# Tail of the second product: paired ACT splits over two groups, transposed tiles kept in the idle `passing` buffers, and a longer DVE lead

A Trainium2 kernel in raw Bass, reviewed for correctness before it was run.

## The reference

~~~python
import numpy as np
import jax
import jax.numpy as jnp
def _softmax(x, axis=-1):
    return jax.nn.softmax(x, axis=axis)
def _gelu(x):
    return jax.nn.gelu(x, approximate=True)
def _silu(x):
    return jax.nn.silu(x)
def _sigmoid(x):
    return jax.nn.sigmoid(x)
def _layernorm(x, axis=-1, eps=1e-05):
    m = jnp.mean(x, axis=axis, keepdims=True)
    v = jnp.var(x, axis=axis, keepdims=True)
    return (x - m) / jnp.sqrt(v + eps)
def _scatter_add(tgt, idx, src, axis=0):
    return tgt.at[idx].add(src)
def _segment_sum(src, seg, n):
    return jax.ops.segment_sum(src, seg, n)
kernel_name = 'mk_adj_resnorm_d1_adj_r2_a5696c'
def setup_inputs(seed: int=0):
    np.random.seed(seed)
    _w = jnp.asarray
    def _rec_inputs():
        import jax
        import jax.numpy as jnp
        _gk = jax.random.key(seed)
        x = -0.0005207 + 1.001 * jax.random.normal(jax.random.fold_in(_gk, 1), (4096, 128), jnp.float32)
        _a = jax.random.bernoulli(jax.random.fold_in(_gk, 2), 0.000488281, (4096, 4096))
        _a = jnp.logical_or(_a, jnp.swapaxes(_a, -1, -2))
        _a = jnp.logical_or(_a, jnp.eye(4096, dtype=bool))
        _af = _a.astype(jnp.float32)
        _af = _af * jax.random.uniform(jax.random.fold_in(_gk, 3), (4096, 4096), jnp.float32, 0.05, 5.41998)
        adj = _af
        return (x, adj)
    x, adj = _rec_inputs()
    def _L0_gnn_setup():
        import jax, jax.numpy as jnp
        import numpy as np
        N = 4096
        C = 128
        key = jax.random.key(seed)
        k1, k2, k3 = jax.random.split(key, 3)
        x = jax.random.normal(k1, (N, C), dtype=jnp.float32)
        evals = jax.random.uniform(k2, (N,), dtype=jnp.float32)
        evecs = jax.random.normal(k3, (N, N), dtype=jnp.float32)
        t = jnp.ones((1,), dtype=jnp.float32)
        return {'x': x, 'evals': evals, 'evecs': evecs, 't': t}
    _L0_gnn_all = _L0_gnn_setup()
    _L0_gnn_in = {k: v for k, v in _L0_gnn_all.items() if k in ('evals', 't')}
    del _L0_gnn_all
    return {'x': x, 'adj': adj, 'L0_gnn_evals': _L0_gnn_in['evals'], 'L0_gnn_t': _L0_gnn_in['t']}
def reference(x, adj, L0_gnn_evals, L0_gnn_t):
    import jax
    import jax.numpy as jnp
    def _L0_gnn_ref(x, evals, evecs, t):
        import jax, jax.numpy as jnp
        import numpy as np
        N = 4096
        C = 128
        t_eff = jnp.clip(t[0], 1e-08, None)
        x_spec = jnp.einsum('nk,nc->kc', evecs, x)
        coefs = jnp.exp(-evals * t_eff)[:, None]
        out = jnp.einsum('nk,kc->nc', evecs, coefs * x_spec)
        return out
    x = _layernorm(x + _L0_gnn_ref(x, L0_gnn_evals, adj, L0_gnn_t), axis=-1)
    return x
_drawn_inputs = setup_inputs
def setup_inputs(seed=0):
    import zlib
    import numpy as np
    out = dict(_drawn_inputs(seed))
    spreads = {}
    factors = {}
    for name, (base, spread) in spreads.items():
        noise = np.random.default_rng([zlib.crc32(name.encode()), seed]).standard_normal(out[name].shape)
        drawn = base * np.exp(spread * noise) if base else spread * noise
        out[name] = jnp.asarray(drawn.astype(out[name].dtype))
    for name, factor in factors.items():
        out[name] = (out[name] * factor).astype(out[name].dtype)
    return out
~~~

## The kernel before

This version passed the check below.

~~~python
from contextlib import ExitStack
import concourse.bass as bass
from concourse import mybir
F32 = mybir.dt.float32
F32R = mybir.dt.float32r
ALU = mybir.AluOpType
ACT = mybir.ActivationFunctionType
P = 128
Q = 32
W = 512
U = W // P
BUFFERS = 4
KEPT = 8
PASSING = 2
TURN = 16
EPS = 1e-5
T_MIN = 1e-8
def heat_layernorm(nc: bass.Bass, x: bass.AP, adj: bass.AP, evals: bass.AP, t: bass.AP, out: bass.AP):
    N, C = x.shape
    G = N // W
    B = N // W
    GROUPS = B * G
    TILES = GROUPS * U
    LAG = G + 1
    KT = N // P
    TURNS = (GROUPS - LAG) // TURN
    TT = TURN * U
    LEAD = LAG * U
    TAIL = TILES - LEAD
    assert C == P and N % W == 0 and TURN == 2 * G == 2 * KEPT and B % 2 == 0 and LAG % 2 == 1
    def rows(a, g):
        if g % 2 == 0:
            return a.rearrange("(g p u) c -> g p u c", p=P, u=U)[g]
        return a.rearrange("(g u p) c -> g p u c", p=P, u=U)[g]
    adj_by_quadrant = adj.rearrange("(g m r) k -> g r m k", r=Q, m=W // Q)
    with ExitStack() as ctx:
        def sb(name, shape, dt=F32):
            return ctx.enter_context(nc.sbuf_tensor(name, shape, dt))
        def sem(name):
            return ctx.enter_context(nc.semaphore(name))
        kept = sb("kept", [P, KEPT, U, W])
        passing = sb("passing", [P, PASSING, U, W])
        again = sb("again", [P, PASSING, W // Q, P])
        turned = sb("turned", [P, U, W])
        x_hi = sb("x_hi", [P, G, U, C], F32R)
        x_lo = sb("x_lo", [P, G, U, C], F32R)
        acc = sb("acc", [P, G, W])
        a_hi = sb("a_hi", [P, BUFFERS, W], F32R)
        a_lo = sb("a_lo", [P, BUFFERS, W], F32R)
        at_hi = sb("at_hi", [P, BUFFERS, W], F32R)
        at_lo = sb("at_lo", [P, BUFFERS, W], F32R)
        y_sb = sb("y_sb", [P, 2, W])
        s_hi = sb("s_hi", [P, 2, 2, U, C], F32R)
        s_lo = sb("s_lo", [P, 2, 2, U, C], F32R)
        ident = sb("ident", [P, P])
        evals_sb = sb("evals_sb", [KT, 2, P])
        t_sb = sb("t_sb", [KT, 1])
        neg_t = sb("neg_t", [KT, 1])
        coef_rows = sb("coef_rows", [KT, 2, P])
        coef = sb("coef", [P, 2, KT])
        eps_sb = sb("eps_sb", [P, 1])
        stats = sb("stats", [P, U, 6])
        mean_var = sb("mean_var", [P, 2, U, 2])
        std = sb("std", [P, 2, U])
        rstd = sb("rstd", [P, 2, U])
        shift = sb("shift", [P, 2, U])
        y_ps = ctx.enter_context(nc.psum_tensor("y_ps", [P, 2, W], F32))
        o_ps = ctx.enter_context(nc.psum_tensor("o_ps", [P, 2, W], F32))
        at_ps = ctx.enter_context(nc.psum_tensor("at_ps", [P, U, W], F32))
        x_loaded = [sem(f"x_loaded{g}") for g in range(G)]
        kept_loaded = [sem(f"kept_loaded{k}") for k in range(KEPT)]
        passing_loaded = [sem(f"passing_loaded{k}") for k in range(PASSING)]
        again_loaded = [sem(f"again_loaded{k}") for k in range(PASSING)]
        spectrum_loaded = sem("spectrum_loaded")
        out_stored = sem("out_stored")
        ident_zeroed = sem("ident_zeroed")
        ident_ready = sem("ident_ready")
        t_ready = sem("t_ready")
        eps_ready = sem("eps_ready")
        coef_rows_ready = sem("coef_rows_ready")
        coef_transposed = sem("coef_transposed")
        coef_ready = sem("coef_ready")
        x_hi_ready = sem("x_hi_ready")
        x_lo_ready = sem("x_lo_ready")
        x_transposed = sem("x_transposed")
        a_hi_ready = sem("a_hi_ready")
        a_lo_ready_dve = sem("a_lo_ready_dve")
        a_lo_ready_pool = sem("a_lo_ready_pool")
        first_done = sem("first_done")
        at_transposed = sem("at_transposed")
        at_turned = sem("at_turned")
        at_hi_ready = sem("at_hi_ready")
        at_lo_ready_dve = sem("at_lo_ready_dve")
        at_lo_ready_pool = sem("at_lo_ready_pool")
        second_done = sem("second_done")
        acc_written = sem("acc_written")
        y_copied = sem("y_copied")
        y_transposed = sem("y_transposed")
        s_scaled = sem("s_scaled")
        s_hi_ready = sem("s_hi_ready")
        s_ready = sem("s_ready")
        rows_transposed = sem("rows_transposed")
        stats_ready = sem("stats_ready")
        mean_var_ready = sem("mean_var_ready")
        std_ready = sem("std_ready")
        rstd_ready = sem("rstd_ready")
        shift_ready = sem("shift_ready")
        rows_ready = sem("rows_ready")
        def adj_tile(n):
            i = n // U
            return kept[:, i // 2 % KEPT, n % U] if i % 2 == 0 else passing[:, i // 2 % PASSING, n % U]
        def own(m):
            return m // U // 2 * U + m % U + 1
        def odd(m):
            return m // U % 2 == 1
        def on_pool(m):
            return m >= TAIL and odd(m)
        def pool_count(m):
            return sum(on_pool(k) for k in range(TAIL, m + 1))
        def at_tile(m):
            return turned[:, m % U] if on_pool(m) else at_ps[:, m % U]
        def at_hi_tile(m):
            return (a_hi if m >= TAIL and (m - TAIL) // BUFFERS % 2 == 0 else at_hi)[:, m % BUFFERS]
        def at_lo_tile(m):
            return (a_lo if m >= TAIL and (m - TAIL) // BUFFERS % 2 == 0 else at_lo)[:, m % BUFFERS]
        def finished(i):
            return i - LAG - 1 - (GROUPS - G)
        def s_made(i):
            return [(i // G - 1, i % G)] if i % G < 2 and G <= i <= GROUPS + 1 else []
        out_rows = [kept[:, 0:2].rearrange("p k u w -> p (k u) w")[:, g] for g in range(G)]
        block = ctx.enter_context(nc.Block())
        @block.sync
        def _(sp):
            def load_kept(i, turn=0):
                sp.dma_start(kept[:, i // 2 % KEPT], rows(adj, i % G)[:, :, bass.ts(turn * 2 + i // G, W)]
                             ).then_inc(kept_loaded[i // 2 % KEPT], 16)
            def load_passing(i, turn=0):
                sp.dma_start(passing[:, i // 2 % PASSING], rows(adj, i % G)[:, :, bass.ts(turn * 2 + i // G, W)]
                             ).then_inc(passing_loaded[i // 2 % PASSING], 16)
            def load_again(j, turn=0):
                for b in range(U):
                    columns = bass.ds(turn * (2 * W) + (j // G * W + b * P), P)
                    sp.dma_start(again[b * Q:(b + 1) * Q, j // 2 % PASSING], adj_by_quadrant[j % G, :, :, columns]
                                 ).then_inc(again_loaded[j // 2 % PASSING], 16)
            def step(i, turn=0):
                j = i - LAG
                if i % 2 == 1:
                    if 0 <= j and i + 7 < GROUPS:
                        sp.wait_ge(at_transposed, turn * (TT // 2) + own(j * U + U - 1))
                        load_kept(i + 7, turn)
                    if i + 4 < GROUPS:
                        sp.wait_ge(first_done, turn * TT + (i + 1) * U)
                        load_passing(i + 4, turn)
                elif 0 <= j and j + 4 < GROUPS:
                    sp.wait_ge(at_turned, turn * (TT // 2) + own(j * U + U - 1))
                    load_again(j + 4, turn)
            for i in range(LAG + 6):
                if i < G:
                    sp.dma_start(acc[:, i].rearrange("p (u c) -> p u c", u=U), rows(x, i)).then_inc(x_loaded[i], 16)
                if i % 2 == 0:
                    load_kept(i)
                elif i < 4:
                    load_passing(i)
                elif i <= LAG + 2:
                    step(i - 4)
                if i == LAG + 1:
                    load_again(1)
                if i == LAG + 3:
                    load_again(3)
            with sp.Fori(0, TURNS) as turn:
                for i in range(LAG, LAG + TURN):
                    step(i, turn)
            for i in range(LAG + TURNS * TURN, GROUPS + LAG):
                step(i)
            for g in range(G):
                sp.wait_ge(rows_ready, U * (g + 1))
                sp.dma_start(rows(out, g), out_rows[g].rearrange("p (u c) -> p u c", u=U)).then_inc(out_stored, 16)
            sp.wait_ge(out_stored, 16 * G)
        @block.gpsimd
        def _(pool):
            pool.memset(ident[:], 0.0).then_inc(ident_zeroed, 1)
            pool.wait_ge(ident_zeroed, 1)
            pool.affine_select(out=ident[:], in_=ident[:], compare_op=ALU.not_equal, fill=1.0, base=0,
                               pattern=[[-1, P]], channel_multiplier=1).then_inc(ident_ready, 1)
            pool.dma_start(evals_sb[:, 0], evals.rearrange("(k p) -> k p", p=P)).then_inc(spectrum_loaded, 16)
            for b in range(B):
                pool.dma_start(evals_sb[b * U:(b + 1) * U, 1].rearrange("k (b c) -> k b c", c=Q),
                              evals[b * W:(b + 1) * W].rearrange("(b k c) -> k b c", k=U, c=Q)
                              ).then_inc(spectrum_loaded, 16)
            pool.dma_start(t_sb[:], t.rearrange("(a b) -> a b", a=1).to_broadcast([KT, 1])).then_inc(spectrum_loaded, 16)
            def split_low(n, turn=0):
                pool.wait_ge(a_hi_ready, turn * TT + (n + 1))
                pool.tensor_tensor(a_lo[:, n % BUFFERS], adj_tile(n), a_hi[:, n % BUFFERS].bitcast(F32),
                                   ALU.subtract).then_inc(a_lo_ready_pool, 1)
            with pool.Fori(0, TURNS) as turn:
                for n in range(LEAD, LEAD + TT):
                    split_low(n, turn)
            for n in range(LEAD + TURNS * TT, TILES):
                split_low(n)
            for m in range(TAIL, TILES):
                if on_pool(m):
                    pool.wait_ge(at_hi_ready, m + 1)
                    pool.tensor_tensor(at_lo_tile(m), turned[:, m % U], at_hi_tile(m).bitcast(F32),
                                       ALU.subtract).then_inc(at_lo_ready_pool, 1)
        @block.scalar
        def _(act):
            def split_high(n, turn=0):
                i = n // U
                if n % U == 0 and i % 2 == 0:
                    act.wait_ge(kept_loaded[i // 2 % KEPT], turn * 16 + 16 * (i // 2 // KEPT + 1))
                if n % U == 0 and i % 2 == 1:
                    act.wait_ge(passing_loaded[i // 2 % PASSING],
                                turn * (16 * TURN // 2 // PASSING) + 16 * (i // 2 // PASSING + 1))
                if n >= BUFFERS:
                    act.wait_ge(first_done, turn * TT + (n + 1 - BUFFERS))
                act.activation(a_hi[:, n % BUFFERS], adj_tile(n), ACT.Copy).then_inc(a_hi_ready, 1)
            def split_high_transposed(m, turn=0):
                if odd(m):
                    act.wait_ge(at_turned, turn * (TT // 2) + own(m))
                    act.wait_ge(second_done, turn * TT + (m + 1 - (2 * BUFFERS if m >= TAIL else BUFFERS)))
                else:
                    act.wait_ge(at_transposed, turn * (TT // 2) + own(m))
                if TAIL <= m < TAIL + BUFFERS:
                    act.wait_ge(first_done, m + 1 - TAIL + TILES - BUFFERS)
                act.activation(at_hi_tile(m), at_tile(m), ACT.Copy).then_inc(at_hi_ready, 1)
            def copy_y(b, turn=0):
                act.wait_ge(first_done, turn * TT + G * U * (b + 1))
                if b >= 1:
                    act.wait_ge(s_ready, turn * 4 + 2 * b)
                act.activation(y_sb[:, 0], y_ps[:, b % 2], ACT.Copy).then_inc(y_copied, 1)
                act.activation(y_sb[:, 1].rearrange("p (k b c) -> p k b c", k=U, c=Q),
                               y_ps[:, b % 2].rearrange("p (b k c) -> p k b c", k=U, c=Q), ACT.Copy).then_inc(y_copied, 1)
            def split_s_high(b, order, turn=0):
                act.wait_ge(s_scaled, turn * 4 + (2 * b + order + 1))
                if b >= 2:
                    act.wait_ge(second_done, turn * TT + G * U * (b - 1))
                act.activation(s_hi[:, b % 2, order], y_sb[:, order].rearrange("p (u c) -> p u c", u=U), ACT.Copy).then_inc(s_hi_ready, 1)
            def deviation(g):
                act.wait_ge(mean_var_ready, g + 1)
                if g >= 2:
                    act.wait_ge(rstd_ready, g - 1)
                act.activation(std[:, g % 2], mean_var[:, g % 2, :, 1], ACT.Sqrt, bias=eps_sb[:]).then_inc(std_ready, 1)
            def normalise(g, u):
                act.wait_ge(shift_ready, g + 1)
                act.activation(out_rows[g][:, u * C:(u + 1) * C], y_ps[:, g % 2, u * C:(u + 1) * C], ACT.Identity,
                               scale=rstd[:, g % 2, u:u + 1], bias=shift[:, g % 2, u:u + 1]).then_inc(rows_ready, 1)
            def step(i, turn=0):
                j = i - LAG
                for u in range(U):
                    if i < GROUPS:
                        split_high(i * U + u, turn)
                    for b, order in s_made(i):
                        if order == 0 and u == 2:
                            copy_y(b, turn)
                    if j >= 0:
                        split_high_transposed(j * U + u, turn)
                    for b, order in s_made(i - 1):
                        if u == 1:
                            split_s_high(b, order, turn)
                    if u == 1 and finished(i) >= 1:
                        deviation(finished(i) - 1)
                    if u == 3 and finished(i) >= 1:
                        normalise(finished(i) - 1, 0)
                    if u < 3 and finished(i) >= 2:
                        normalise(finished(i) - 2, u + 1)
            for g in range(G):
                act.wait_ge(x_loaded[g], 16)
                act.activation(x_hi[:, g], acc[:, g].rearrange("p (u c) -> p u c", u=U), ACT.Copy).then_inc(x_hi_ready, 1)
                step(g)
                act.wait_ge(x_transposed, g + 1)
                act.wait_ge(x_lo_ready, g + 1)
                act.activation(acc[:, g], at_ps[:, g % U], ACT.Copy).then_inc(acc_written, 1)
            act.wait_ge(spectrum_loaded, 16 * (B + 2))
            act.wait_ge(t_ready, 1)
            act.activation(coef_rows[:], evals_sb[:], ACT.Exp, scale=neg_t[:]).then_inc(coef_rows_ready, 1)
            step(G)
            with act.Fori(0, TURNS) as turn:
                for i in range(LAG, LAG + TURN):
                    step(i, turn)
            act.wait_ge(eps_ready, 1)
            for i in range(LAG + TURNS * TURN, GROUPS + LAG):
                step(i)
            for u in range(1, U):
                normalise(G - 3, u)
            for g in (G - 2, G - 1):
                deviation(g)
                for u in range(U):
                    normalise(g, u)
        @block.vector
        def _(dve):
            dve.memset(eps_sb[:], EPS).then_inc(eps_ready, 1)
            def split_low(n):
                dve.wait_ge(a_hi_ready, n + 1)
                dve.tensor_tensor(a_lo[:, n % BUFFERS], adj_tile(n), a_hi[:, n % BUFFERS].bitcast(F32),
                                  ALU.subtract).then_inc(a_lo_ready_dve, 1)
            def turn_tile(m, turn=0):
                j = m // U
                if m % U == 0:
                    dve.wait_ge(again_loaded[j // 2 % PASSING],
                                turn * (16 * U * TURN // 2 // PASSING) + 16 * U * (j // 2 // PASSING + 1))
                if not on_pool(m):
                    dve.wait_ge(at_lo_ready_dve, turn * TT + (m - U + 1 - pool_count(m - U)))
                k = m % U
                dve.transpose(at_tile(m).rearrange("p (m r) -> p m r", r=Q),
                              again[:, j // 2 % PASSING, :, k * Q:(k + 1) * Q]).then_inc(at_turned, 1)
            def split_low_transposed(m, turn=0):
                dve.wait_ge(at_hi_ready, turn * TT + (m + 1))
                dve.tensor_tensor(at_lo_tile(m), at_tile(m),
                                  at_hi_tile(m).bitcast(F32), ALU.subtract).then_inc(at_lo_ready_dve, 1)
            def accumulate(j, turn=0):
                dve.wait_ge(second_done, turn * TT + U * (j + 1))
                dve.tensor_tensor(acc[:, j % G], o_ps[:, j % 2], acc[:, j % G], ALU.add).then_inc(acc_written, 1)
            def scale_s(b, order, turn=0):
                dve.wait_ge(y_transposed, turn * 4 + (2 * b + order + 1))
                c = coef[:, order, bass.ds(turn * (2 * U) + b * U, U)].unsqueeze(2).to_broadcast([P, U, C])
                dve.tensor_tensor(y_sb[:, order].rearrange("p (u c) -> p u c", u=U),
                                  y_ps[:, b % 2].rearrange("p (u c) -> p u c", u=U), c, ALU.mult).then_inc(s_scaled, 1)
            def split_s_low(b, order, turn=0):
                dve.wait_ge(s_hi_ready, turn * 4 + (2 * b + order + 1))
                dve.tensor_tensor(s_lo[:, b % 2, order], y_sb[:, order].rearrange("p (u c) -> p u c", u=U),
                                  s_hi[:, b % 2, order].bitcast(F32), ALU.subtract).then_inc(s_ready, 1)
            def statistics(g):
                dve.wait_ge(rows_transposed, g + 1)
                for u in range(U):
                    dve.bn_stats(stats[:, u], y_ps[:, g % 2, u * C:(u + 1) * C]).then_inc(stats_ready, 1)
                dve.wait_ge(stats_ready, U * (g + 1))
                if g >= 2:
                    dve.wait_ge(std_ready, g - 1)
                for u in range(U):
                    last = dve.bn_aggr(mean_var[:, g % 2, u], stats[:, u])
                last.then_inc(mean_var_ready, 1)
            def shift_and_scale(g):
                dve.wait_ge(std_ready, g + 1)
                if g >= 2:
                    dve.wait_ge(rows_ready, U * (g - 1))
                dve.reciprocal(rstd[:, g % 2], std[:, g % 2]).then_inc(rstd_ready, 1)
                dve.wait_ge(rstd_ready, g + 1)
                dve.scalar_tensor_tensor(shift[:, g % 2], mean_var[:, g % 2, :, 0], -1.0, rstd[:, g % 2],
                                         ALU.mult, ALU.mult).then_inc(shift_ready, 1)
            def tile_step(i, u, turn=0):
                j = i - LAG
                m = j * U + u
                for b, order in s_made(i):
                    if u == 3:
                        scale_s(b, order, turn)
                for b, order in s_made(i - 1):
                    if u == 0:
                        split_s_low(b, order, turn)
                if u == 0 and finished(i) >= 1:
                    shift_and_scale(finished(i) - 1)
                if u == 3 and finished(i) >= 0:
                    statistics(finished(i))
                if j >= 0 and m + 2 < TILES and not on_pool(m + 2):
                    split_low_transposed(m + 2, turn)
                if j >= 0 and m + 4 < TILES and odd(m + 4):
                    turn_tile(m + 4, turn)
            def step(i, turn=0):
                for u in range(1, U):
                    tile_step(i, u, turn)
                tile_step(i + 1, 0, turn)
                if i >= LAG:
                    accumulate(i - LAG, turn)
            for g in range(G):
                dve.wait_ge(x_hi_ready, g + 1)
                dve.tensor_tensor(x_lo[:, g], acc[:, g].rearrange("p (u c) -> p u c", u=U),
                                  x_hi[:, g].bitcast(F32), ALU.subtract).then_inc(x_lo_ready, 1)
                for n in range(g * U, (g + 1) * U):
                    split_low(n)
            dve.wait_ge(spectrum_loaded, 16 * (B + 2))
            dve.tensor_scalar(neg_t[:], t_sb[:], T_MIN, -1.0, ALU.max, ALU.mult).then_inc(t_ready, 1)
            for n in range(G * U, LEAD):
                split_low(n)
            dve.wait_ge(coef_transposed, 1)
            dve.tensor_copy(coef[:].rearrange("p o k -> p (o k)"), o_ps[:, 0, 0:2 * KT]).then_inc(coef_ready, 1)
            dve.wait_ge(coef_ready, 1)
            for u in range(U):
                tile_step(G, u)
            split_low_transposed(0)
            split_low_transposed(1)
            tile_step(LAG, 0)
            with dve.Fori(0, TURNS) as turn:
                for i in range(LAG, LAG + TURN):
                    step(i, turn)
            for i in range(LAG + TURNS * TURN, GROUPS + LAG):
                step(i)
            statistics(G - 1)
            shift_and_scale(G - 1)
        @block.tensor
        def _(pe):
            pe.wait_ge(ident_ready, 1)
            def transpose_tiles(m):
                for u in range(U):
                    last = pe.transpose(at_ps[:, m % U, u * P:(u + 1) * P],
                                        kept[:, m // U // 2 % KEPT, u, m % U * P:(m % U + 1) * P], ident[:])
                last.then_inc(at_transposed, 1)
            def first_product(n, turn=0):
                i, y = n // U, y_ps[:, n // U // G % 2]
                g, u = i % G, n % U
                first, end = g == 0 and u == 0, g == G - 1 and u == U - 1
                hi, lo = a_hi[:, n % BUFFERS], a_lo[:, n % BUFFERS]
                pe.wait_ge(a_hi_ready, turn * TT + (n + 1))
                if first and i // G >= 2:
                    pe.wait_ge(s_scaled, turn * 4 + 2 * (i // G - 1))
                pe.matmul(y, x_hi[:, g, u], hi, start=first, stop=False)
                pe.matmul(y, x_lo[:, g, u], hi, start=False, stop=False)
                if n < LEAD:
                    pe.wait_ge(a_lo_ready_dve, n + 1)
                else:
                    pe.wait_ge(a_lo_ready_pool, turn * TT + (n + 1 - LEAD))
                pe.matmul(y, x_hi[:, g, u], lo, start=False, stop=end).then_inc(first_done, 1)
            def second_product(m, turn=0):
                j, k, o = m // U, m % U, o_ps[:, m // U % 2]
                s_h, s_l = s_hi[:, j // G % 2, j % 2, k], s_lo[:, j // G % 2, j % 2, k]
                hi, lo = at_hi_tile(m), at_lo_tile(m)
                if k == 0:
                    if j % G < 2:
                        pe.wait_ge(s_ready, turn * 4 + (2 * (j // G) + j % G + 1))
                    pe.wait_ge(acc_written, turn * TURN + (G + j - 1))
                pe.wait_ge(at_hi_ready, turn * TT + (m + 1))
                pe.matmul(o, s_h, hi, start=k == 0, stop=False)
                pe.matmul(o, s_l, hi, start=False, stop=False)
                if on_pool(m):
                    pe.wait_ge(at_lo_ready_pool, pool_count(m))
                elif m >= TAIL:
                    pe.wait_ge(at_lo_ready_dve, m + 1 - pool_count(m))
                else:
                    pe.wait_ge(at_lo_ready_dve, turn * TT + (m + 1))
                pe.matmul(o, s_h, lo, start=False, stop=k == U - 1).then_inc(second_done, 1)
            def transpose_y(b, order, turn=0):
                pe.wait_ge(y_copied, turn * 4 + 2 * (b + 1))
                if order == 1:
                    pe.wait_ge(s_scaled, turn * 4 + (2 * b + 1))
                for k in range(U):
                    last = pe.transpose(y_ps[:, b % 2, k * C:(k + 1) * C], y_sb[:, order, k * P:(k + 1) * P], ident[:])
                last.then_inc(y_transposed, 1)
            def transpose_rows(g):
                pe.wait_ge(acc_written, GROUPS + g + 1)
                if g >= 2:
                    pe.wait_ge(rows_ready, U * (g - 1))
                for u in range(U):
                    last = pe.transpose(y_ps[:, g % 2, u * C:(u + 1) * C], acc[:, g, u * P:(u + 1) * P], ident[:])
                last.then_inc(rows_transposed, 1)
            def step(i, turn=0):
                j = i - LAG
                for u in range(U):
                    m = j * U + u
                    if j >= 0 and m + 3 < TILES and not odd(m + 3):
                        transpose_tiles(m + 3)
                    if i < GROUPS:
                        first_product(i * U + u, turn)
                    for b, order in s_made(i):
                        if u == 1:
                            transpose_y(b, order, turn)
                    if j >= 0:
                        second_product(m, turn)
                    if u == 1 and finished(i) >= 0:
                        transpose_rows(finished(i))
            for g in range(G):
                pe.wait_ge(x_loaded[g], 16)
                if g >= U:
                    pe.wait_ge(acc_written, g - U + 1)
                for u in range(U):
                    last = pe.transpose(at_ps[:, g % U, u * P:(u + 1) * P], acc[:, g, u * C:(u + 1) * C], ident[:])
                last.then_inc(x_transposed, 1)
                pe.wait_ge(x_lo_ready, g + 1)
                step(g)
            pe.wait_ge(coef_rows_ready, 1)
            for order in range(2):
                last = pe.transpose(o_ps[:, 0, order * KT:(order + 1) * KT], coef_rows[:, order],
                                    ident[0:KT, 0:KT])
            last.then_inc(coef_transposed, 1)
            step(G)
            pe.wait_ge(acc_written, G)
            for m in range(3):
                transpose_tiles(m)
            with pe.Fori(0, TURNS) as turn:
                for i in range(LAG, LAG + TURN):
                    step(i, turn)
            for i in range(LAG + TURNS * TURN, GROUPS + LAG):
                step(i)
            transpose_rows(G - 1)
def kernel(x, adj, L0_gnn_evals, L0_gnn_t):
    import numpy as np
    from concourse import bacc
    from concourse.bass_utils import run_bass_kernel_spmd
    nc = bacc.Bacc("TRN2", target_bir_lowering=False, num_devices=1)
    given = {"x": x, "adj": adj, "evals": L0_gnn_evals, "t": L0_gnn_t}
    arrays = {name: np.ascontiguousarray(a) for name, a in given.items()}
    ins = [nc.dram_tensor(name, a.shape, mybir.dt.from_np(a.dtype), kind="ExternalInput").ap()
           for name, a in arrays.items()]
    out = nc.dram_tensor("out", arrays["x"].shape, F32, kind="ExternalOutput").ap()
    heat_layernorm(nc, *ins, out)
    return run_bass_kernel_spmd(nc, [arrays], core_ids=[0]).results[0]["out"]
~~~

## The change

Once the first product has consumed its last adjacency tiles, both `passing` slots are idle, so the separate `turned` buffer is dropped and the odd tail groups are transposed into those slots. With two slots instead of one, the Vector engine can turn a tile seven positions ahead. The Scalar engine can then split an even group and the following odd group alternately in one step. `hi_count` gives the `at_hi_ready` value that matches the new order, and new waits on `first_done` and `at_lo_ready_pool` protect the reused slots.

~~~diff
--- before.py
+++ after.py
@@ -40,9 +40,8 @@
             return ctx.enter_context(nc.semaphore(name))
         kept = sb("kept", [P, KEPT, U, W])
         passing = sb("passing", [P, PASSING, U, W])
         again = sb("again", [P, PASSING, W // Q, P])
-        turned = sb("turned", [P, U, W])
         x_hi = sb("x_hi", [P, G, U, C], F32R)
         x_lo = sb("x_lo", [P, G, U, C], F32R)
         acc = sb("acc", [P, G, W])
         a_hi = sb("a_hi", [P, BUFFERS, W], F32R)
@@ -108,18 +107,28 @@
         rows_ready = sem("rows_ready")
         def adj_tile(n):
             i = n // U
             return kept[:, i // 2 % KEPT, n % U] if i % 2 == 0 else passing[:, i // 2 % PASSING, n % U]
+        def hi_order(j):
+            if j * U <= TAIL:
+                return [[j * U + u] for u in range(U)]
+            return [[j * U + u, (j + 1) * U + u] if j % 2 == 0 else [] for u in range(U)]
+        def hi_count(m):
+            if m < TAIL + U:
+                return m + 1
+            return m // (2 * U) * (2 * U) + 2 * (m % U) + 1 + odd(m)
         def own(m):
             return m // U // 2 * U + m % U + 1
         def odd(m):
             return m // U % 2 == 1
         def on_pool(m):
             return m >= TAIL and odd(m)
         def pool_count(m):
             return sum(on_pool(k) for k in range(TAIL, m + 1))
+        def turned_tile(m):
+            return passing[:, (m // U // 2 + 1) % PASSING, m % U]
         def at_tile(m):
-            return turned[:, m % U] if on_pool(m) else at_ps[:, m % U]
+            return turned_tile(m) if on_pool(m) else at_ps[:, m % U]
         def at_hi_tile(m):
             return (a_hi if m >= TAIL and (m - TAIL) // BUFFERS % 2 == 0 else at_hi)[:, m % BUFFERS]
         def at_lo_tile(m):
             return (a_lo if m >= TAIL and (m - TAIL) // BUFFERS % 2 == 0 else at_lo)[:, m % BUFFERS]
@@ -198,10 +207,10 @@
             for n in range(LEAD + TURNS * TT, TILES):
                 split_low(n)
             for m in range(TAIL, TILES):
                 if on_pool(m):
-                    pool.wait_ge(at_hi_ready, m + 1)
-                    pool.tensor_tensor(at_lo_tile(m), turned[:, m % U], at_hi_tile(m).bitcast(F32),
+                    pool.wait_ge(at_hi_ready, hi_count(m))
+                    pool.tensor_tensor(at_lo_tile(m), turned_tile(m), at_hi_tile(m).bitcast(F32),
                                        ALU.subtract).then_inc(at_lo_ready_pool, 1)
         @block.scalar
         def _(act):
             def split_high(n, turn=0):
@@ -252,9 +261,10 @@
                     for b, order in s_made(i):
                         if order == 0 and u == 2:
                             copy_y(b, turn)
                     if j >= 0:
-                        split_high_transposed(j * U + u, turn)
+                        for m in hi_order(j)[u]:
+                            split_high_transposed(m, turn)
                     for b, order in s_made(i - 1):
                         if u == 1:
                             split_s_high(b, order, turn)
                     if u == 1 and finished(i) >= 1:
@@ -298,14 +308,18 @@
                 if m % U == 0:
                     dve.wait_ge(again_loaded[j // 2 % PASSING],
                                 turn * (16 * U * TURN // 2 // PASSING) + 16 * U * (j // 2 // PASSING + 1))
                 if not on_pool(m):
-                    dve.wait_ge(at_lo_ready_dve, turn * TT + (m - U + 1 - pool_count(m - U)))
+                    dve.wait_ge(at_lo_ready_dve, turn * TT + (m - U + 1))
+                elif m < TAIL + 4 * U:
+                    dve.wait_ge(first_done, TILES - (2 * U if m < TAIL + 2 * U else 0))
+                else:
+                    dve.wait_ge(at_lo_ready_pool, pool_count(m - 4 * U))
                 k = m % U
                 dve.transpose(at_tile(m).rearrange("p (m r) -> p m r", r=Q),
                               again[:, j // 2 % PASSING, :, k * Q:(k + 1) * Q]).then_inc(at_turned, 1)
             def split_low_transposed(m, turn=0):
-                dve.wait_ge(at_hi_ready, turn * TT + (m + 1))
+                dve.wait_ge(at_hi_ready, turn * TT + hi_count(m))
                 dve.tensor_tensor(at_lo_tile(m), at_tile(m),
                                   at_hi_tile(m).bitcast(F32), ALU.subtract).then_inc(at_lo_ready_dve, 1)
             def accumulate(j, turn=0):
                 dve.wait_ge(second_done, turn * TT + U * (j + 1))
@@ -351,10 +365,11 @@
                 if u == 3 and finished(i) >= 0:
                     statistics(finished(i))
                 if j >= 0 and m + 2 < TILES and not on_pool(m + 2):
                     split_low_transposed(m + 2, turn)
-                if j >= 0 and m + 4 < TILES and odd(m + 4):
-                    turn_tile(m + 4, turn)
+                ahead = 4 if m + 4 < TAIL + U else 7
+                if j >= 0 and m + ahead < TILES and odd(m + ahead):
+                    turn_tile(m + ahead, turn)
             def step(i, turn=0):
                 for u in range(1, U):
                     tile_step(i, u, turn)
                 tile_step(i + 1, 0, turn)
@@ -415,9 +430,9 @@
                 if k == 0:
                     if j % G < 2:
                         pe.wait_ge(s_ready, turn * 4 + (2 * (j // G) + j % G + 1))
                     pe.wait_ge(acc_written, turn * TURN + (G + j - 1))
-                pe.wait_ge(at_hi_ready, turn * TT + (m + 1))
+                pe.wait_ge(at_hi_ready, turn * TT + hi_count(m))
                 pe.matmul(o, s_h, hi, start=k == 0, stop=False)
                 pe.matmul(o, s_l, hi, start=False, stop=False)
                 if on_pool(m):
                     pe.wait_ge(at_lo_ready_pool, pool_count(m))
~~~

## The check

The check is the build for the chip, then a run in the instruction-level simulator with its race detector on. The run must end, and the outputs must be finite and agree with the reference within bounds. The ways it can end:

A. it passes
B. a data race: two accesses to the same memory (SBUF, PSUM or DRAM) that nothing orders, a PSUM bank conflict among them
C. a semaphore race: a wait that different increments can meet, or an increment or clear that is not ordered with a wait and can change what the wait sees
D. deadlock or hang: instructions wait on each other for ever, whether the build finds the cycle, the simulator stops, or the run times out
E. NaN or inf turns up in an output or on the way
F. wrong values: finite, but they differ from the reference by more than the check allows
G. a read of memory that was never written or still holds another tile's data, or an access out of bounds
H. the build refuses the kernel: no space, an operand or instruction that the hardware rules do not allow, or a check of the builder such as low-precision accumulation
I. the chip stops the program with an error

## The review, before the run

The numbers are G=8, U=4, GROUPS=64, TILES=256, LAG=9, LEAD=36, TAIL=220 and TURNS=3. The loops cover steps 9 to 56 and steps 57 to 72 are unrolled. Every altered rule takes effect at group j=55 or later, so it uses absolute counts with turn=0. Inside the loops `hi_count(m)` is m+1 and `ahead` is 4, as before.

**`passing` reused as turned storage (least trusted place).** `(m // U // 2 + 1) % PASSING` puts j=55, 59, 63 in slot 0 and j=57, 61 in slot 1.
- Adjacency group 61 is the last in slot 0 and group 63 the last in slot 1. No `load_passing` follows them.
- For j=55 the DVE waits `first_done` >= 248, which is 4·(61+1). For j=57 it waits for 256, which is all of group 63.
- `first_done` follows the low product. That product waits on `a_hi_ready` and `a_lo_ready_pool`, so the ACT and Pool reads of the slot are both covered.
- For j=59, 61, 63 the wait is `at_lo_ready_pool` >= `pool_count(m - 4 * U)`, which starts at 1, 5 and 9. Those are the Pool reads of the tiles two odd groups earlier. Pool itself waited on `at_hi_ready`, so ACT's read is covered too.

**Order of `at_hi_ready`.** ACT emits 0 to 223, then 224, 228, 225, 229, 226, 230, 227, 231, and so on. `hi_count` gives 225 for 224, 226 for 228, 227 for 225 and 232 for 231. This matches the emitted order, and Pool, DVE and PE all use it. Groups 56 to 63 are each emitted once.

**`at_turned` order.** With `ahead` 4, tiles up to 223 are turned. With 7, m=221..224 turns 228..231, m=229..232 turns 236..239, m=237..240 turns 244..247, and m=245..248 turns 252..255. None is skipped and the order rises, so `own` still holds for ACT and for `load_again`.

**`a_hi`/`a_lo` reuse.** ACT on 228 waits `second_done` >= 221, so tile 220 has been consumed. Pool writes `a_lo` only after ACT's increment, so the same wait covers it. Even groups use `at_hi`/`at_lo`. Tile 232's PE transpose is issued after `second_product(228)`, so 224 is finished.

**`at_ps` banks.** In the tail only even groups use them. `transpose_tiles(224)` follows `second_product(220)`, hence both readers of tile 216. DVE reads a bank only after ACT's split of that tile. No bank conflict found.

**Deadlock, step 64/65.**
- DVE turns 228 at (64,1). `accumulate(54)` has already waited `second_done` 220, past the last first product.
- DVE (64,2) splits 224 and turns 229. At (64,3), `scale_s(7,0)` needs PE's `transpose_y`, which needs ACT's `copy_y` in step 64. DVE then splits 225, which needs count 227, so ACT must have done 228; that tile is already turned.
- ACT's `split_s_high(7,0)` now comes after 229, turned at (64,2). DVE's `split_s_low` at (65,0) follows it.
- ACT 227 needs PE's transpose at the start of step 65, issued before `second_product(224)` waits on `s_ready`. ACT 231 needs turn 231 from (65,0). No cycle.

**Deadlock, steps 66 to 72.**
- `statistics(0)` at (66,3) comes before DVE's wait for count 235. ACT's `deviation(0)` comes after 233 and 237, turned by (66,2).
- `transpose_rows(2)` needs `rows_ready` 4, from ACT step 68 u=2, which holds no splits.
- In step 69, `transpose_rows(3)` needs `rows_ready` 8 from `normalise(1,3)` at u=2. The splits of 242 and 246 before it need only PE step 68 and DVE (68,3).
- Steps 70 to 72 repeat the pattern and close.

**`again`.** Loads 59, 61, 63 wait `at_turned` 112, 116, 120, which precede the turns that need them. `load_again(57)` waits only for 108.

**Build and numerics.** `turned_tile` is a [128, 512] fp32 view like the old `turned`, and SBUF use falls by 8 KiB per partition. The arithmetic and PSUM accumulation order are unchanged. `kept[:, 0:2]` is reused for output only after groups 48 and 50 are consumed.

Chances: A 92%, B 3%, C 1%, D 2%, E 0.3%, F 0.7%, G 0.5%, H 0.4%, I 0.1%.

Forecast: A.

## The result

The version passed the check.

## An earlier try

An earlier version of this change deadlocked:

~~~text
DeadlockException: Deadlock detected!
simulate(): machine quiescent with 18 timeline(s) still parked — deadlock:
  core 0 I-1691: parked on SemWait { wait: SyncWait { sync_type: semaphore, id: 137, ant_name: Some("at_turned"), wait_mode: sem_ge_imm, wait_value: Some(113), wait_reg: None }, receive_overhead_ns: 4 }
  core 0 I-2512: parked on SemWait { wait: SyncWait { sync_type: semaphore, id: 138, ant_name: Some("at_hi_ready"), wait_mode: sem_ge_imm, wait_value: Some(227), wait_reg: None }, receive_overhead_ns: 7 }
  core 0 I-2514: parked on DeviceAcquire { device: Engine { engine: DVE, component: WAIT_STAGE }, role: OTHER, parts: DeviceParts { mask: 65535, mode: 0 } }
  core 0 I-430: parked on SemWait { wait: SyncWait { sync_type: semaphore, id: 137, ant_name: Some("at_turned"), wait_mode: sem_ge_imm, wait_value: Some(116), wait_reg: None }, receive_overhead_ns: 0 }
  core 0 I-4439: parked on SemWait { wait: SyncWait { sync_type: semaphore, id: 147, ant_name: Some("s_ready"), wait_mode: sem_ge_imm, wait_value: Some(15), wait_reg: None }, receive_overhead_ns: 12 }
[cut]
~~~

From that version to this one:

~~~diff
--- before.py
+++ after.py
@@ -366,7 +366,7 @@
                     statistics(finished(i))
                 if j >= 0 and m + 2 < TILES and not on_pool(m + 2):
                     split_low_transposed(m + 2, turn)
-                ahead = 4 if m + 4 < TAIL + U else 5
+                ahead = 4 if m + 4 < TAIL + U else 7
                 if j >= 0 and m + ahead < TILES and odd(m + ahead):
                     turn_tile(m + ahead, turn)
             def step(i, turn=0):
~~~

## Which parts matter

Each of these was run through the same check:

- the change without its part at lines 256 to 302 (from `split_high_transposed(j * U + u, turn)`) of the kernel before: failed with a data race ("RaceCondition: Single-core race (core 0) / READ(passing) without proper synchronization with prior op WRITE(passing) which is DVE instruction #463, but this READ is only synchronized with DVE instructions through #461. / Prior Instruction I-2504 : DVE StreamTranspose wait:S[again_loaded0]>=960 out=[dt.float32@passing_set+2048:[[4096, 128], [1, 512]]] in=[dt.float32@again_set:[[4096, 128], [128, 16], [1, 32]]]  update:S[at_turned]++1")
- the change without its part at lines 307 to 307 (from `dve.wait_ge(at_hi_ready, turn * TT + (m + 1))`) of the kernel before: failed with a data race ("PsumBankConflict: PSUM bank conflict (core 0): DVE READ(at_ps) and the earlier PE WRITE(at_ps) both use PSUM bank 5, partitions 0-31, and nothing orders them: the earlier instruction is PE instruction #1984 and engine DVE is only synchronized with PE instructions through #1977. Two engines may not access one 2048-byte PSUM bank within the same 32-partition quadrant at the same time, reads included and whether or not their bytes overlap (here partitions 0-127 on PE and 0-127 on DVE): the bank is one single-ported RAM per partition and the hardware does no")

## Why

**Numbers.** TAIL = 220 and LAG = 9, and group j is worked in step j + 9. Everything below except the neutral edit lies in the unrolled steps after the loops, so turn = 0.

**The lead of seven.** In step 65, u = 0, ACT runs tile 224 and then 228, because `hi_order(56)` is paired. Tile 228 waits `at_turned` >= `own(228)` = 113.

On the DVE, `tile_step(64, 3)` has m = 223. It runs `split_low_transposed(225)`, whose `hi_count(225)` is 224 + 2 + 1 = 227. In the new order the 225th to 227th increments are tiles 224, 228 and 225. So DVE cannot pass until ACT has done 228, and ACT cannot do 228 until DVE has turned it.

With `ahead` = 7, tile 228 is turned at m = 221, in `tile_step(64, 1)`, two tile steps earlier. `split_s_low(7, 0)` in `tile_step(65, 0)` has the same kind of need. ACT's `split_s_high(7, 0)` stands after tile 229, and 229 is turned at m = 222.

The earlier try decides this. With `ahead` = 5, tile 228 is turned at m = 223, and `turn_tile` stands below `split_low_transposed(225)` in that same call. DVE parked above the only instruction that could release ACT. The dump shows both ends, `at_turned` at 113 and `at_hi_ready` at 227, with the next DVE instruction held at its wait stage.

The other two waits shown fit as consequences. `s_ready` at 15 is the wait of `second_product(224)`, which needs the `split_s_low(7, 0)` queued behind the parked DVE. `at_turned` at 116 is SP's wait before `load_again(61)`. By the same count a lead of 6 would turn 228 at m = 222, ahead of the split of 225; not run.

**`hi_count` must match ACT's order at every consumer.** With only the DVE wait put back to m + 1, tile 225 waits for 226. In the paired order that value is reached by tile 228, so ACT's wait on `at_transposed` for 225 is no longer behind it. The run reported DVE reading `at_ps` against a PE write in bank 5. If banks follow the order of allocation (two for `y_ps`, two for `o_ps`), bank 5 is `at_ps[:, 1]`, which is tile 225's. Tile 224 is safe either way, since both formulas give 225.

**The reverse mismatch.** The other left-out part covers two places: ACT's order and the new waits in `turn_tile`. It raced on `passing`. The prior write waits `again_loaded0` >= 960, which only the first tile of group 57 does, so it is tile 228. At offset 2048, counted in elements like the steps, that is slot 1.

The message does not name the reader. In the old order Pool's `hi_count(228)` = 226 is met by tile 225, three increments before 228. ACT itself still waits `at_turned` 113. So the count points to Pool reading `turned_tile(228)` early.

**Reuse of `passing`.** Group 61 last uses slot 0 and group 63 slot 1. `turn_tile` waits `first_done` 248 and 256, then `at_lo_ready_pool` of the tile two odd groups earlier (group j - 4).

By program order these waits look already implied. Before 228 is turned, `accumulate(54)` has waited `second_done` 220. PE issues `second_product(219)` after `first_product(255)`. For 236, `accumulate(56)` has waited past the tiles of group 55. No run leaves out these waits alone, so whether they are needed is not settled.

**Neutral edit.** Dropping `pool_count(m - U)` changes nothing: an odd tile not on Pool lies below TAIL, where that term is 0.

## On a chip

The simulator pass does not test the chip's own timing or the rounding of its float32r products; nothing shown covers a chip run of this kernel. The race-detector pass matters there, since the Trainium skill's "PSUM — Partial Sum Buffer" reports that colliding bank accesses on the chip end in status 1004, mostly with wrong data, rather than a stall.

## The review in hindsight

The forecast was right. The step that decided it was the trace of steps 64 and 65: "DVE then splits 225, which needs count 227, so ACT must have done 228; that tile is already turned." That is the circle in which the earlier try hung, and the review closed it by counting that m = 221 turns 228.

The other deciding step was writing out ACT's order and checking `hi_count` against it for Pool, DVE and PE. The run without the DVE wait failed by breaking that agreement; the race in the other run, which also lacked the new waits, fits the same break, though its message does not name the reader.

One harmless point is the ranking. The review named the reuse of `passing` as least trusted, yet its own remark that `accumulate(54)` lies "past the last first product" seems already to order that reuse for tile 228. The narrower margin was the lead, where five instead of seven hangs. The review did not say how small a slip there would be fatal.

## What to carry to other kernels

When one engine's order of work is permuted, a semaphore count can name a different tile. Write out the new order and recompute the wait in every consumer, because one left at the old formula gave a PSUM bank conflict here. Then find each wait that now covers an extra tile and, where the waiting engine itself makes something that tile needs, check that it does so above its own wait in code order: a lead of five put it just below and deadlocked, and seven cleared it.
